# A change to a kernel

A Trainium2 kernel in raw Bass. Each change is traced through the code before it is run; then its result is given, and at the end why.

## The inputs

The reference program's inputs, by name, type and shape:

~~~text
L0_attn_x: float32 [16, 256, 128]
L0_attn_W: float32 [128, 512]
L0_attn_b: float32 [512]
L0_attn_input_bias: float32 [128]
L0_attn_scale: float32 [128]
L0_ffn_rW1: float32 [64, 128]
L0_ffn_rb1: float32 [64]
L0_ffn_ln_g: float32 [64]
L0_ffn_ln_b: float32 [64]
L0_ffn_rW2: float32 [8, 64]
L0_ffn_rb2: float32 [8]
L0_ffn_qW: float32 [8, 128, 128]
L0_ffn_qb: float32 [8, 128]
L0_ffn_kW: float32 [8, 128, 128]
L0_ffn_kb: float32 [8, 128]
L0_ffn_vW: float32 [8, 128, 128]
L0_ffn_vb: float32 [8, 128]
L0_ffn_oW: float32 [8, 128, 128]
L0_ffn_ob: float32 [8, 128]
~~~

## The kernel

This version passes the check below. Parts that the changes do not touch are left out, as marked.

~~~python
import concourse.bass as bass
from concourse import mybir
from contextlib import ExitStack
fp32 = mybir.dt.float32
bf16 = mybir.dt.bfloat16
ALU = mybir.AluOpType
ACT = mybir.ActivationFunctionType
AX = mybir.AxisListType
B, T, D = 16, 256, 128
TILES = B * T // 128
GROUPS = TILES // 4
GT = 4 * 128
NE, H, DH = 8, 16, 8
R = D // 2
PAIRS = H // 2
UNITS = 2 * PAIRS
CAP = 10.0
SCALE = float(DH) ** -0.5
BELOW = -3.0e38
def xlstm_moe_attention(nc, x, W, b4, ib, scale, rW1, rb1, ln_g, ln_b, rW2, rb2,
                        qW, qb, kW, kb, vW, vb, oW, ob, out):
    ctx = ExitStack()
    with ctx:
        def sb(name, shape, dt=fp32):
            return ctx.enter_context(nc.sbuf_tensor(name, shape, dt))
        def ps(name, shape):
            return ctx.enter_context(nc.psum_tensor(name, shape, fp32))
        def sem(name):
            return ctx.enter_context(nc.semaphore(name))
        w_gates = sb("w_gates", [128, 4 * D])
        b_gates = sb("b_gates", [128, 4])
        b_in = sb("b_in", [128, 1])
        b_ti = sb("b_ti", [128, 1])
        b_no = sb("b_no", [128, 1])
        scale_bc = sb("scale_bc", [128, D])
        rw1 = sb("rw1", [128, R])
        rw2 = sb("rw2", [2 * R, 2 * NE])
        rb1_bc = sb("rb1_bc", [128, R])
        lng_bc = sb("lng_bc", [128, R])
        lnb_bc = sb("lnb_bc", [128, R])
        rb2_bc = sb("rb2_bc", [128, NE])
# ... lines 42 to 45 left out
        q_b = sb("q_b", [128, PAIRS])
        k_b = sb("k_b", [128, PAIRS])
        v_b = sb("v_b", [128, H * NE * DH])
        ob_w = sb("ob_w", [NE, D])
# ... lines 50 to 56 left out
        xs = sb("xs", [128, TILES * D])
# ... lines 58 to 69 left out
        g_z = sb("g_z", [128, T])
# ... lines 71 to 73 left out
        s_f = sb("s_f", [128, T])
        s_i = sb("s_i", [128, T])
        i_z = sb("i_z", [128, T])
        run_n = sb("run_n", [128, T])
        run_c = sb("run_c", [128, T])
# ... lines 79 to 105 left out
        oh = sb("oh", [128, 4 * NE])
        diff = sb("diff", [128, 2])
        ediff = sb("ediff", [128, 2])
        gsum = sb("gsum", [128, 2])
        g_e = sb("g_e", [128, 2 * 2 * NE])
        oh_w = sb("oh_w", [128, 4 * 128])
        g_w = sb("g_w", [128, 2 * 128])
# ... lines 113 to 125 left out
        ps_t = [ps(f"ps_t{i}", [128, 512]) for i in range(2)]
        ps_v = ps("ps_v", [128, 512])
        ps_m = ps("ps_m", [128, 512])
        names = """x_in w_in w_small zero ident_ready consts b_ready tail_zero
        stats1 mv1_ready ve1_ready rs1_ready xn_ready xn_ps xnT_ready fi_ps r_ready a_ready fi_ready oz_ps oz_ready
        i_ready ea_ready ln_ready f_ready m_ready df_sum df_ready di_ready sf_ready si_ready iz_ready n_ready c_ready
        ne_ready dn_ready rdn_ready h_ready
# ... lines 133 to 142 left out
        def seq(tab, g, per):
            return tab[:, bass.ds(g * per, per)]
        def bc(ap, n):
            return ap.rearrange("p (a o) -> p a o", o=1).to_broadcast([ap.shape[0], ap.shape[1], n])
        def tile2(ap):
            return ap.rearrange("p (a b) -> p a b", a=2)
        def over_tiles(ap):
# ... lines 150 to 152 left out
        @block.sync
        def _(sp):
            xv = x.rearrange("b (h p) d -> p (b h) d", p=128)
            for c in range(4):
                sp.dma_start(xs[:, c * 1024:(c + 1) * 1024].rearrange("p (a d) -> p a d", a=8),
                             xv[:, c * 8:(c + 1) * 8, :]).then_inc(s["x_in"], 16)
            sp.dma_start(q_w[:, :], qW).then_inc(s["w_in"], 16)
            sp.dma_start(k_w[:, :], kW).then_inc(s["w_in"], 16)
            sp.dma_start(v_w[:, :], vW).then_inc(s["w_in"], 16)
            sp.dma_start(o_w[:, :], oW).then_inc(s["w_in"], 16)
            sp.dma_start(v_b[:, :], vb.to_broadcast([128, H * NE * DH])).then_inc(s["w_in"], 16)
            yv = out.rearrange("b (h p) d -> p (b h) d", p=128)
            with sp.Fori(0, B) as b:
                sp.wait_ge(s["y_ready"], b + 2)
                sp.dma_start(yv[:, bass.ds(2 * b, 2), :], tile2(seq(xs, b, 2 * D))).then_inc(s["y_out"], 16)
            sp.wait_ge(s["y_out"], 16 * B)
        @block.gpsimd
        def _(pool):
            pool.sem_inc(s["osum_ready"], 1)
            pool.memset(ident[:, :], 0.0).then_inc(s["zero"], 1)
            pool.wait_ge(s["zero"], 1)
            pool.affine_select(out=ident[:, :], in_=ident[:, :], compare_op=ALU.not_equal, fill=1.0, base=0,
                               pattern=[[-1, 128]], channel_multiplier=1).then_inc(s["ident_ready"], 1)
            pool.memset(mhalf[:, :], -0.5).then_inc(s["consts"], 1)
            pool.memset(cap[:, :], CAP).then_inc(s["consts"], 1)
            for e in range(NE):
                pool.memset(rev[:, e:e + 1], float(NE - e)).then_inc(s["consts"], 1)
# ... lines 180 to 182 left out
            def rsqrt(dst, src, given, done, q):
                pool.wait_ge(s[given], q + 1)
                pool.tensor_tensor(dst[:, :], src[:, :], mhalf[:, :], ALU.pow).then_inc(s[done], 1)
            def xlstm(sl, q):
                if sl == 2:
                    rsqrt(rs1, ve1, "ve1_ready", "rs1_ready", q)
                if sl == 6:
                    pool.wait_ge(s["fi_ready"], q + 1)
                    pool.tensor_tensor(g_i[:, :], g_i[:, :], cap[:, :].to_broadcast([128, T]), ALU.mult).then_inc(s["i_ready"], 1)
                if sl == 9:
                    pool.wait_ge(s["m_ready"], q + 1)
                    pool.tensor_tensor(d_f[:, :], g_r[:, :], run_m[:, 0:T], ALU.add).then_inc(s["df_sum"], 1)
                    pool.tensor_tensor(d_i[:, :], g_i[:, :], run_m[:, 1:T + 1], ALU.subtract).then_inc(s["di_ready"], 1)
                    pool.wait_ge(s["df_sum"], q + 1)
                    pool.tensor_tensor(d_f[:, :], d_f[:, :], run_m[:, 1:T + 1], ALU.subtract).then_inc(s["df_ready"], 1)
                if sl == 11:
                    pool.wait_ge(s["si_ready"], q + 1)
                    pool.tensor_tensor(i_z[:, :], s_i[:, :], g_z[:, :], ALU.mult).then_inc(s["iz_ready"], 1)
            def routing(sl, q):
                if sl == 2:
                    rsqrt(rms, ms, "ms_ready", "rms_ready", q)
                if sl == 4:
                    rsqrt(rs2, ve2, "ve2_ready", "rs2_ready", q)
                if sl == 7:
                    rsqrt(rs3, ve3, "ve3_ready", "rs3_ready", q)
                if sl == 8:
                    pool.wait_ge(s["hrn_ready"], 2 * q + 2)
                    pool.tensor_tensor(tile2(hr_g[:, :]), tile2(hr_n[:, :]), over_tiles(lng_bc[:, :]), ALU.mult).then_inc(s["hrg_ready"], 1)
                    pool.wait_ge(s["hrg_ready"], q + 1)
                    pool.tensor_tensor(tile2(hr_b[:, :]), tile2(hr_g[:, :]), over_tiles(lnb_bc[:, :]), ALU.add).then_inc(s["hrb_ready"], 1)
            def scaled(b, u):
                n = UNITS * b + u
# ... lines 215 to 219 left out
            def summed(b, p):
# ... lines 221 to 224 left out
                pool.tensor_tensor(o_sum[:, p * T:(p + 1) * T], o_m[:, 0:T], o_m[:, T:2 * T],
                                   ALU.add).then_inc(s["osum_ready"], 1)
            def attention(b, q2, q1):
                last = q2 is None
                for sl in range(2, UNITS + 2):
                    if sl > 2 and sl % 2 == 0:
                        summed(b, (sl - 4) // 2)
                    if sl - 1 < UNITS:
                        scaled(b, sl - 1)
                    elif not last:
                        scaled(b + 1, sl - 1 - UNITS)
                    if q2 is not None:
                        routing(sl, q2)
                    if q1 is not None:
                        xlstm(sl, q1)
                summed(b, PAIRS - 1)
            pool.wait_ge(s["w_small"], 16 * NSMALL)
            for sl in range(2, UNITS + 2):
                xlstm(sl, 0)
            for sl in range(2, UNITS + 2):
                routing(sl, 0)
                xlstm(sl, 1)
            scaled(0, 0)
# ... lines 248 to 251 left out
        @block.scalar
        def _(act):
            act.sem_inc(s["pT_ready"], 2)
            act.wait_ge(s["tail_zero"], 1)
            small = [(w_gates[:, :], W), (b_gates[:, :], b4), (b_in[:, :], ib),
                     (scale_bc[:, :], scale.to_broadcast([128, D])), (rw1[:, :], rW1),
                     (rw2[0:R, 0:NE], rW2), (rw2[R:2 * R, NE:2 * NE], rW2),
                     (rb1_bc[:, :], rb1.to_broadcast([128, R])), (lng_bc[:, :], ln_g.to_broadcast([128, R])),
                     (lnb_bc[:, :], ln_b.to_broadcast([128, R])), (rb2_bc[:, :], rb2.to_broadcast([128, NE])),
                     (q_b[:, :], qb), (k_b[:, :], kb), (ob_w[:, :], ob)]
            assert len(small) == NSMALL
            for dst, src in small:
                act.dma_start(dst, src).then_inc(s["w_small"], 16)
            act.wait_ge(s["w_small"], 16 * NSMALL)
            act.activation(b_ti[:, :], b_in[:, :], ACT.Identity, bias=b_gates[:, 0:1]).then_inc(s["b_ready"], 1)
            act.wait_ge(s["b_ready"], 1)
            act.mul(b_ti[:, :], b_ti[:, :], 1.0 / CAP).then_inc(s["b_ready"], 1)
            act.mul(b_no[:, :], b_gates[:, 2:3], -1.0).then_inc(s["b_ready"], 1)
            act.mul(k_b[:, :], k_b[:, :], SCALE).then_inc(s["b_ready"], 1)
            act.wait_ge(s["b_ready"], 4)
            def xlstm_psum(sl, q):
                if sl == 4:
                    act.wait_ge(s["xn_ps"], q + 1)
                    act.activation(x_nT[:, :], ps_m[:, 0:T], ACT.Copy).then_inc(s["xnT_ready"], 1)
                if sl == 5:
                    act.wait_ge(s["fi_ps"], q + 1)
                    act.activation(g_r[:, :], ps_m[:, 0:T], ACT.Relu, bias=b_gates[:, 1:2])
                    act.activation(g_a[:, :], ps_m[:, 0:T], ACT.Abs, bias=b_gates[:, 1:2]).then_inc(s["a_ready"], 1)
                    act.activation(g_i[:, :], ps_m[:, T:2 * T], ACT.Tanh, bias=b_ti[:, 0:1],
                                   scale=1.0 / CAP).then_inc(s["fi_ready"], 1)
                if sl == 8:
                    act.wait_ge(s["oz_ps"], q + 1)
                    act.activation(g_o[:, :], ps_m[:, 0:T], ACT.Exp, bias=b_no[:, 0:1], scale=-1.0)
                    act.activation(g_z[:, :], ps_m[:, T:2 * T], ACT.Tanh, bias=b_gates[:, 3:4]).then_inc(s["oz_ready"], 1)
            def xlstm_log(sl, q):
                if sl == 7:
                    act.wait_ge(s["ea_ready"], q + 1)
                    act.activation(g_a[:, :], g_a[:, :], ACT.Ln, bias=1.0).then_inc(s["ln_ready"], 1)
            def xlstm_exp(sl, q):
                if sl == 6:
                    act.wait_ge(s["a_ready"], q + 1)
                    act.activation(g_a[:, :], g_a[:, :], ACT.Exp, scale=-1.0).then_inc(s["ea_ready"], 1)
                if sl == 10:
                    act.wait_ge(s["di_ready"], q + 1)
                    act.activation(s_i[:, :], d_i[:, :], ACT.Exp).then_inc(s["si_ready"], 1)
                    act.wait_ge(s["df_ready"], q + 1)
                    act.activation(s_f[:, :], d_f[:, :], ACT.Exp).then_inc(s["sf_ready"], 1)
            def xlstm(sl, q):
                xlstm_psum(sl, q)
                xlstm_log(sl, q)
                xlstm_exp(sl, q)
            def routing(sl, q):
                if sl == 2:
                    act.wait_ge(s["h_ps"], q + 1)
                    for j in range(2):
                        act.activation(sq[:, j * 128:(j + 1) * 128], ps_m[:, j * 128:(j + 1) * 128], ACT.Square,
                                       accum_out=ssq[:, j:j + 1]).then_inc(s["ssq_ready"], 1)
                    act.activation(h_tok[:, :], ps_m[:, 0:T], ACT.Copy).then_inc(s["htok_ready"], 1)
                if sl == 6:
                    act.wait_ge(s["xn2_ps"], q + 1)
                    act.activation(x_hT[:, :], ps_m[:, 0:T], ACT.Copy).then_inc(s["xhT_ready"], 1)
                if sl == 9:
                    act.wait_ge(s["hrT_ps"], q + 1)
                    act.activation(hr_T[:, :], ps_m[:, 0:128], ACT.Relu).then_inc(s["hrT_ready"], 1)
                if sl == 13:
                    act.wait_ge(s["diff_ready"], q + 1)
                    act.activation(ediff[:, :], diff[:, :], ACT.Exp).then_inc(s["ediff_ready"], 1)
                if sl == 15:
                    act.wait_ge(s["gT_ps"], q + 1)
                    act.activation(g_T[:, :], ps_m[0:NE, 0:T], ACT.Copy).then_inc(s["gT_ready"], 1)
                if sl == 14:
                    if later(q):
                        act.wait_ge(s["v_ps"], PAIRS * q)
                    act.activation(x_cur[:, :], x_hT[:, :], ACT.Copy).then_inc(s["xcur_ready"], 1)
            def exps(b, u):
                n = UNITS * b + u
                act.wait_ge(s["negmax_ready"], n + 1)
                for c in range(4):
                    act.activation(prob[u % 4][:, c * T:(c + 1) * T], ps_s[u % 2][:, c * T:(c + 1) * T], ACT.Exp,
                                   bias=negmax[:, (u % 4) * 4 + c:(u % 4) * 4 + c + 1],
                                   accum_out=den[:, (u % 4) * 4 + c:(u % 4) * 4 + c + 1]).then_inc(s["probs_ready"], 1)
            def to_sbuf(b, u, h):
                n = UNITS * b + u
                act.wait_ge(s["pT_ps"], 2 * n + 1 + h)
                act.activation(probT[u % 2][:, h * 512:(h + 1) * 512], ps_t[h][:, :], ACT.Copy).then_inc(s["pT_ready"], 1)
            def attention(b, q2, q1):
                for sl in range(2, UNITS + 2):
                    to_sbuf(b, sl - 2, 0)
                    if q2 is not None:
                        routing(sl, q2)
                    if q1 is not None:
                        xlstm_psum(sl, q1)
                    to_sbuf(b, sl - 2, 1)
                    if q1 is not None:
                        xlstm_log(sl, q1)
                    if sl < UNITS:
                        exps(b, sl)
                    elif q2 is not None:
                        exps(b + 1, sl - UNITS)
                    if q1 is not None:
                        xlstm_exp(sl, q1)
            for sl in range(2, UNITS + 2):
                xlstm(sl, 0)
            for sl in range(2, UNITS + 2):
                routing(sl, 0)
                xlstm(sl, 1)
            exps(0, 0)
# ... lines 359 to 364 left out
        def _(dve):
            dve.sem_inc(s["y_ready"], 1)
            dve.sem_inc(s["om_ready"], 1)
            dve.memset(rw2[:, :], 0.0).then_inc(s["tail_zero"], 1)
            def moments(st, mv, ve, src, width, n_stats, n_mv, n_ve, q):
                for j in range(2):
# ... lines 371 to 377 left out
            def x_tiles(q):
                return [xs[:, bass.ds(q * 2 * D + j * D, D)] for j in range(2)]
            def xlstm(sl, q):
                if sl == 2:
                    moments(st1, mv1, ve1, x_tiles(q), D, "stats1", "mv1_ready", "ve1_ready", q)
                if sl == 3:
                    dve.wait_ge(s["rs1_ready"], q + 1)
                    for j in range(2):
                        dve.tensor_scalar(x_n[:, j * D:(j + 1) * D], x_tiles(q)[j], mv1[:, 2 * j:2 * j + 1],
                                          rs1[:, j:j + 1], ALU.subtract, ALU.mult).then_inc(s["xn_ready"], 1)
                if sl == 8:
                    dve.wait_ge(s["ln_ready"], q + 1)
                    dve.scalar_tensor_tensor(g_r[:, :], g_r[:, :], -1.0, g_a[:, :], ALU.mult,
                                             ALU.subtract).then_inc(s["f_ready"], 1)
                    dve.wait_ge(s["i_ready"], q + 1)
                    dve.wait_ge(s["f_ready"], q + 1)
                    dve.tensor_tensor_scan(run_m[:, 1:T + 1], g_r[:, :], g_i[:, :], 0.0, ALU.add,
                                           ALU.max).then_inc(s["m_ready"], 1)
                if sl == 11:
                    dve.wait_ge(s["sf_ready"], q + 1)
                    dve.tensor_tensor_scan(run_n[:, :], s_f[:, :], s_i[:, :], 0.0, ALU.mult, ALU.add).then_inc(s["n_ready"], 1)
                if sl == 12:
                    dve.wait_ge(s["n_ready"], q + 1)
                    dve.tensor_scalar(run_n[:, :], run_n[:, :], 1e-6, None, ALU.add).then_inc(s["ne_ready"], 1)
                    dve.wait_ge(s["iz_ready"], q + 1)
                    dve.tensor_tensor_scan(run_c[:, :], s_f[:, :], i_z[:, :], 0.0, ALU.mult, ALU.add).then_inc(s["c_ready"], 1)
                    dve.wait_ge(s["ne_ready"], q + 1)
                    dve.wait_ge(s["oz_ready"], q + 1)
                    dve.scalar_tensor_tensor(dn[:, :], g_o[:, :], 1.0, run_n[:, :], ALU.add, ALU.mult).then_inc(s["dn_ready"], 1)
                if 13 <= sl < 17:
                    k = sl - 13
                    if k == 0:
                        dve.wait_ge(s["dn_ready"], q + 1)
                    dve.reciprocal(rdn[:, k * 64:(k + 1) * 64], dn[:, k * 64:(k + 1) * 64]).then_inc(s["rdn_ready"], 1)
                if sl == 17:
                    dve.wait_ge(s["c_ready"], q + 1)
                    dve.wait_ge(s["rdn_ready"], 4 * q + 4)
                    dve.tensor_tensor(hid[:, :], run_c[:, :], rdn[:, :], ALU.mult).then_inc(s["h_ready"], 1)
            steps = [0]
            def choose(rank, q):
                def step(ins):
                    steps[0] += 1
                    ins.then_inc(s["top"], 1)
                    dve.wait_ge(s["top"], TOP_STEPS * q + steps[0])
                lg3, eq3 = tile2(lg[:, :]), tile2(eq[:, :])
                o = tile2(oh[:, rank * 2 * NE:(rank + 1) * 2 * NE])
# ... lines 424 to 429 left out
                step(dve.tensor_tensor(o, eq3, bc(hit[:, :], NE), ALU.is_equal))
                if rank == 0:
                    step(dve.scalar_tensor_tensor(lg3, o, BELOW, lg3, ALU.mult, ALU.add))
            def gates(q):
                def step(ins):
                    steps[0] += 1
                    ins.then_inc(s["top"], 1)
                    dve.wait_ge(s["top"], TOP_STEPS * q + steps[0])
                steps[0] = 11
                g = [gate[:, bass.ds(r * TILES + 2 * q, 2)] for r in range(2)]
                dve.wait_ge(s["ediff_ready"], q + 1)
                step(dve.tensor_scalar(gsum[:, :], ediff[:, :], 1.0, None, ALU.add))
                step(dve.reciprocal(gsum[:, :], gsum[:, :]))
                dve.tensor_scalar(g[0], gsum[:, :], 1.0, None, ALU.mult)
                step(dve.tensor_tensor(g[1], ediff[:, :], gsum[:, :], ALU.mult))
                for r in range(2):
                    step(dve.tensor_tensor(tile2(g_e[:, r * 2 * NE:(r + 1) * 2 * NE]),
                                           tile2(oh[:, r * 2 * NE:(r + 1) * 2 * NE]), bc(g[r], NE), ALU.mult))
                assert steps[0] == TOP_STEPS
                dve.tensor_tensor(tile2(g_w[:, :])[:, :, 0:NE], tile2(g_e[:, 0:2 * NE]), tile2(g_e[:, 2 * NE:4 * NE]),
                                  ALU.add).then_inc(s["gw_ready"], 1)
            def routing(sl, q):
                if sl == 2:
                    dve.wait_ge(s["ssq_ready"], 2 * q + 2)
                    dve.tensor_scalar(ms[:, :], ssq[:, :], 1.0 / D, 1e-8, ALU.mult, ALU.add).then_inc(s["ms_ready"], 1)
                if sl == 3:
                    dve.wait_ge(s["htok_ready"], q + 1)
                    dve.wait_ge(s["rms_ready"], q + 1)
                    for j in range(2):
                        h_j = h_tok[:, j * D:(j + 1) * D]
                        dve.scalar_tensor_tensor(h_j, h_j, rms[:, j:j + 1], scale_bc[:, :], ALU.mult,
                                                 ALU.mult).then_inc(s["h3_ready"], 1)
                    dve.wait_ge(s["h3_ready"], 2 * q + 2)
                    dve.tensor_tensor(seq(xs, q, 2 * D), seq(xs, q, 2 * D), h_tok[:, :], ALU.add).then_inc(s["x1_ready"], 1)
                if sl == 4:
                    dve.wait_ge(s["x1_ready"], q + 1)
                    moments(st2, mv2, ve2, x_tiles(q), D, "stats2", "mv2_ready", "ve2_ready", q)
                if sl == 5:
                    dve.wait_ge(s["rs2_ready"], q + 1)
                    for j in range(2):
                        dve.tensor_scalar(x_n2[:, j * D:(j + 1) * D], x_tiles(q)[j], mv2[:, 2 * j:2 * j + 1],
                                          rs2[:, j:j + 1], ALU.subtract, ALU.mult).then_inc(s["xn2_ready"], 1)
                if sl == 7:
                    dve.wait_ge(s["hr_ps"], q + 1)
                    dve.tensor_tensor(tile2(hr[:, :]), tile2(ps_m[:, 0:2 * R]), over_tiles(rb1_bc[:, :]),
                                      ALU.add).then_inc(s["hr_ready"], 1)
                    dve.wait_ge(s["hr_ready"], q + 1)
                    moments(st3, mv3, ve3, [hr[:, j * R:(j + 1) * R] for j in range(2)], R, "stats3", "mv3_ready", "ve3_ready", q)
                if sl == 8:
# ... lines 479 to 491 left out
                if sl == 12:
                    for c in range(4):
                        src = oh[:, c * NE:(c + 1) * NE].rearrange("p (o e f) -> p o e f", o=1, f=1)
                        dst = oh_w[:, c * 128:(c + 1) * 128].rearrange("p (h e d) -> p h e d", h=2, e=NE)
                        dve.tensor_copy(dst, src.to_broadcast([128, 2, NE, DH])).then_inc(s["ohw_ready"], 1)
                if sl == 13:
                    dve.wait_ge(s["mask_ps"], q + 1)
                    dve.tensor_scalar(seq(mask, q, 2 * T), ps_m[:, :], 1.0, None, ALU.mult).then_inc(s["mask_ready"], 1)
                if sl == 14:
                    gates(q)
                if sl == 16:
                    dve.wait_ge(s["ob_ps"], q + 1)
                    dve.tensor_tensor(seq(xs, q, 2 * D), seq(xs, q, 2 * D), ps_m[:, 0:2 * D], ALU.add).then_inc(s["ob_ready"], 1)
            def qk_evac(b, p):
                n = PAIRS * b + p
                if p == 0:
                    dve.wait_ge(s["mask_ready"], b + 1)
                dve.wait_ge(s["qk_ps"], n + 1)
                qp = ps_m[:, 0:T].rearrange("p (o t) -> p o t", o=1).to_broadcast([128, 2, T])
                dve.scalar_tensor_tensor(tile2(q_m[p % 2][:, :]), qp, q_b[:, p:p + 1], tile2(seq(mask, b, 2 * T)),
                                         ALU.add, ALU.mult).then_inc(s["q_ready"], 1)
                dve.tensor_scalar(k_m[p % 2][:, :], ps_m[:, T:2 * T], SCALE, k_b[:, p:p + 1],
                                  ALU.mult, ALU.add).then_inc(s["k_ready"], 1)
            def v_evac(b, p):
                n = PAIRS * b + p
                dve.wait_ge(s["v_ps"], n + 1)
                dve.tensor_tensor(tile2(v_m[p % 4][:, :]), tile2(ps_m[:, 0:2 * 128]),
                                  over_tiles(v_b[:, p * 128:(p + 1) * 128]), ALU.add).then_inc(s["v_ready"], 1)
            def maxes(b, u):
                n = UNITS * b + u
                dve.wait_ge(s["scores_ready"], n + 1)
                dve.tensor_reduce(negmax[:, (u % 4) * 4:(u % 4) * 4 + 4],
                                  ps_s[u % 2][:, :].rearrange("p (c k) -> p c k", c=4), AX.X, ALU.max,
                                  negate=True).then_inc(s["negmax_ready"], 1)
# ... lines 526 to 533 left out
            def masked(b, p):
                n = PAIRS * b + p
                dve.wait_ge(s["pv_ps"], 2 * n + 2)
                dve.wait_ge(s["osum_ready"], n + 1)
                dve.tensor_tensor(o_m[:, :], ps_v[:, :], seq(mask, b, 2 * T), ALU.mult).then_inc(s["om_ready"], 1)
            def attention(b, q2, q1):
                last = q2 is None
                for sl in range(2, UNITS + 2):
                    if sl - 1 < UNITS:
                        factors(b, sl - 1)
                    elif not last:
                        factors(b + 1, sl - 1 - UNITS)
                    if q2 is not None:
                        routing(sl, q2)
                    if sl < UNITS:
                        maxes(b, sl)
                    elif not last:
                        maxes(b + 1, sl - UNITS)
                    p = sl // 2 + 1
                    evac = qk_evac if sl % 2 == 0 else v_evac
                    if p < PAIRS:
                        evac(b, p)
                    elif not last:
                        evac(b + 1, p - PAIRS)
                    if sl % 2 == 1:
                        masked(b, (sl - 2) // 2)
                    if q1 is not None:
                        xlstm(sl, q1)
                dve.wait_ge(s["out_ps"], b + 2)
                dve.tensor_tensor(seq(xs, b, 2 * D), ps_m[:, 0:2 * D], seq(xs, b, 2 * D), ALU.add).then_inc(s["y_ready"], 1)
            dve.wait_ge(s["x_in"], 16 * 4)
            dve.wait_ge(s["w_small"], 16 * NSMALL)
            dve.wait_ge(s["consts"], 12)
            for sl in range(2, UNITS + 2):
                xlstm(sl, 0)
            for sl in range(2, UNITS + 2):
                routing(sl, 0)
                xlstm(sl, 1)
            dve.wait_ge(s["w_in"], 16 * 5)
            dve.wait_ge(s["b_ready"], 4)
            qk_evac(0, 0)
            v_evac(0, 0)
            maxes(0, 0)
# ... lines 577 to 585 left out
        def _(pe):
            pe.sem_inc(s["out_ps"], 1)
            pe.wait_ge(s["ident_ready"], 1)
            pe.wait_ge(s["w_small"], 16 * NSMALL)
            def xlstm(sl, q, alone):
                if sl == 4:
                    pe.wait_ge(s["xn_ready"], 2 * q + 2)
                    if alone and q == 1:
                        pe.wait_ge(s["htok_ready"], 1)
                    for j in range(2):
                        last = pe.transpose(ps_m[:, j * 128:(j + 1) * 128], x_n[:, j * 128:(j + 1) * 128], ident[:, :])
                    last.then_inc(s["xn_ps"], 1)
                if sl == 5:
                    pe.wait_ge(s["xnT_ready"], q + 1)
                    pe.matmul(ps_m[:, 0:T], w_gates[:, D:2 * D], x_nT[:, :], start=True, stop=True)
                    pe.matmul(ps_m[:, T:2 * T], w_gates[:, 0:D], x_nT[:, :], start=True, stop=True).then_inc(s["fi_ps"], 1)
                if sl == 8:
                    pe.wait_ge(s["fi_ready"], q + 1)
                    if alone and q == 1:
                        pe.wait_ge(s["hr_ready"], 1)
                    pe.matmul(ps_m[:, 0:T], w_gates[:, 2 * D:3 * D], x_nT[:, :], start=True, stop=True)
                    pe.matmul(ps_m[:, T:2 * T], w_gates[:, 3 * D:4 * D], x_nT[:, :], start=True, stop=True).then_inc(s["oz_ps"], 1)
            def routing(sl, q, alone):
                if sl == 2:
                    pe.wait_ge(s["h_ready"], q + 1)
                    for j in range(2):
                        last = pe.transpose(ps_m[:, j * 128:(j + 1) * 128], hid[:, j * 128:(j + 1) * 128], ident[:, :])
                    last.then_inc(s["h_ps"], 1)
                if sl == 6:
                    pe.wait_ge(s["xn2_ready"], 2 * q + 2)
                    if alone:
                        pe.wait_ge(s["fi_ready"], 2)
                    for j in range(2):
                        last = pe.transpose(ps_m[:, j * 128:(j + 1) * 128], x_n2[:, j * 128:(j + 1) * 128], ident[:, :])
                    last.then_inc(s["xn2_ps"], 1)
                if sl == 7:
                    pe.wait_ge(s["xhT_ready"], q + 1)
                    for j in range(2):
                        last = pe.matmul(ps_m[:, j * R:(j + 1) * R], x_hT[:, j * 128:(j + 1) * 128], rw1[:, :], start=True, stop=True)
                    last.then_inc(s["hr_ps"], 1)
                if sl == 9:
                    pe.wait_ge(s["hrb_ready"], q + 1)
                    if alone:
                        pe.wait_ge(s["oz_ready"], 2)
                    pe.transpose(ps_m[:, 0:128], hr_b[:, :], ident[:, :]).then_inc(s["hrT_ps"], 1)
                if sl == 10:
                    pe.wait_ge(s["hrT_ready"], q + 1)
                    pe.matmul(ps_m[:, 0:2 * NE], hr_T[:, :], rw2[:, :], start=True, stop=True).then_inc(s["lg_ps"], 1)
                if sl == 13:
                    pe.wait_ge(s["ohw_ready"], 4 * q + 4)
                    for c in range(4):
                        last = pe.transpose(ps_m[:, c * 128:(c + 1) * 128], oh_w[:, c * 128:(c + 1) * 128], ident[:, :])
                    last.then_inc(s["mask_ps"], 1)
                if sl == 15:
                    pe.wait_ge(s["gw_ready"], q + 1)
                    if alone:
                        pe.wait_ge(s["mask_ready"], 1)
                    for j in range(2):
                        last = pe.transpose(ps_m[:, j * 128:(j + 1) * 128], g_w[:, j * 128:(j + 1) * 128], ident[:, :])
                    last.then_inc(s["gT_ps"], 1)
                if sl == 16:
                    pe.wait_ge(s["gT_ready"], q + 1)
                    for j in range(2):
                        last = pe.matmul(ps_m[:, j * D:(j + 1) * D], g_T[:, j * 128:(j + 1) * 128], ob_w[:, :], start=True, stop=True)
                    last.then_inc(s["ob_ps"], 1)
            routing_read = {2: "htok_ready", 6: "xhT_ready", 7: "hr_ready", 9: "hrT_ready", 10: "lg_ready",
                            13: "mask_ready", 15: "gT_ready", 16: "ob_ready"}
            xlstm_read = {4: "xnT_ready", 5: "fi_ready", 8: "oz_ready"}
            def qk_proj(b, p):
                pe.matmul(ps_m[:, 0:T], q_w[:, p * 128:(p + 1) * 128], x_cur[:, :], start=True, stop=True)
                pe.matmul(ps_m[:, T:2 * T], k_w[:, p * 128:(p + 1) * 128], x_cur[:, :], start=True,
                          stop=True).then_inc(s["qk_ps"], 1)
            def v_proj(b, p):
                pe.wait_ge(s["k_ready"], PAIRS * b + p + 1)
                for c in range(2):
                    last = pe.matmul(ps_m[:, c * 128:(c + 1) * 128], x_cur[:, c * 128:(c + 1) * 128],
# ... lines 662 to 710 left out
            def attention(b, q2, q1):
                last = q2 is None
                for sl in range(2, UNITS + 2):
                    p = sl // 2 + 1
                    n = PAIRS * b + p
                    routes, runs = q2 is not None and sl in routing_read, q1 is not None and sl in xlstm_read
                    to_keys(b, sl - 2)
                    if sl == 2:
                        pe.wait_ge(s["y_ready"], b + 1)
                    elif routes or runs or (sl % 2 == 0 and (p <= PAIRS or not last)):
                        pe.wait_ge(s["v_ready" if sl % 2 == 0 else "k_ready"], n if sl % 2 == 0 else n + 1)
                    if routes:
                        routing(sl, q2, False)
                    if runs:
                        xlstm(sl, q1, False)
                    if sl < UNITS:
                        scores(b, sl)
                    elif not last:
                        scores(b + 1, sl - UNITS)
                    if routes:
                        pe.wait_ge(s[routing_read[sl]], q2 + 1)
                    if runs:
                        pe.wait_ge(s[xlstm_read[sl]], q1 + 1)
                    proj = qk_proj if sl % 2 == 0 else v_proj
                    if p < PAIRS:
                        proj(b, p)
                    elif not last:
                        if sl == UNITS - 2:
                            pe.wait_ge(s["xcur_ready"], q2 + 1)
                        proj(b + 1, p - PAIRS)
                    values(b, sl - 2)
                if not last:
                    pe.wait_ge(s["v_ready"], PAIRS * (b + 1) + 2)
                project(b)
            for sl in range(2, UNITS + 2):
                xlstm(sl, 0, True)
            for sl in range(2, UNITS + 2):
                if sl == 2:
                    pe.wait_ge(s["oz_ready"], 1)
                routing(sl, 0, True)
                xlstm(sl, 1, True)
            pe.wait_ge(s["w_in"], 16 * 5)
            pe.wait_ge(s["xcur_ready"], 1)
            pe.wait_ge(s["ob_ready"], 1)
            qk_proj(0, 0)
            v_proj(0, 0)
# ... lines 757 to 763 left out
                attention(b, b + 1, b + 2)
            attention(B - 2, B - 1, None)
            attention(B - 1, None, None)
NSMALL = 14
TOP_STEPS = 16
def kernel(**inputs):
    import numpy as np
# ... lines 771 to 789 left out
    args = [nc.dram_tensor("in_" + k, v.shape, mybir.dt.from_np(v.dtype), kind="ExternalInput").ap()
            for k, v in arrays.items()]
    out = nc.dram_tensor("out_0", (B, T, D), fp32, kind="ExternalOutput").ap()
# ... lines 793 to 796 left out
~~~

## The check

Each version is built for the chip and then run in the instruction-level simulator with its race detector on. The run must end, and the outputs must be finite and agree with the reference within bounds. A version can fail by a data race, a semaphore race, a deadlock, NaN or inf, wrong values, a read of memory that it has not written, or a refusal by the build. The simulator fills memory that was never written with NaN and refuses most reads of bytes that still belong to an earlier tile. The race detector takes semaphore waits and drains, with what follows from them, as order. Queue order serves between TensorE's matmuls and transposes, except in the row-tile case below; on another engine it does not order a compute instruction's write after an earlier compute instruction's read, whatever the distance. It also counts as data races, when nothing orders them, two engines on one PSUM bank and 32-partition quadrant, reads included; two matmuls from different row tiles of one tiling mode into one bank and quadrant; and two Pool instructions in which different Q7 cores both read or both write the same 16 partitions, the cores being counted from each operand's start partition. A wait on an engine's compute instruction covers its earlier compute instructions. Most reads of SBUF or PSUM bytes last written under another tensor's name are refused, padding included.

## Change 1, to the kernel above

~~~diff
--- before.py
+++ after.py
@@ -126,7 +126,7 @@
         ps_t = [ps(f"ps_t{i}", [128, 512]) for i in range(2)]
         ps_v = ps("ps_v", [128, 512])
         ps_m = ps("ps_m", [128, 512])
-        names = """x_in w_in w_small zero ident_ready consts b_ready tail_zero
+        names = """x_in x_first w_in w_first w_small kb_ready zero ident_ready consts b_ready tail_zero
         stats1 mv1_ready ve1_ready rs1_ready xn_ready xn_ps xnT_ready fi_ps r_ready a_ready fi_ready oz_ps oz_ready
         i_ready ea_ready ln_ready f_ready m_ready df_sum df_ready di_ready sf_ready si_ready iz_ready n_ready c_ready
         ne_ready dn_ready rdn_ready h_ready
@@ -153,14 +153,24 @@
         @block.sync
         def _(sp):
             xv = x.rearrange("b (h p) d -> p (b h) d", p=128)
-            for c in range(4):
-                sp.dma_start(xs[:, c * 1024:(c + 1) * 1024].rearrange("p (a d) -> p a d", a=8),
-                             xv[:, c * 8:(c + 1) * 8, :]).then_inc(s["x_in"], 16)
+            sp.dma_start(xs[:, 0:4 * D].rearrange("p (a d) -> p a d", a=4), xv[:, 0:4, :]).then_inc(s["x_first"], 16)
+            small = [(scale_bc[:, :], scale.to_broadcast([128, D])), (rw1[:, :], rW1),
+                     (rb1_bc[:, :], rb1.to_broadcast([128, R])), (lng_bc[:, :], ln_g.to_broadcast([128, R])),
+                     (lnb_bc[:, :], ln_b.to_broadcast([128, R])), (rb2_bc[:, :], rb2.to_broadcast([128, NE])),
+                     (q_b[:, :], qb), (k_b[:, :], kb), (ob_w[:, :], ob)]
+            assert len(small) + 2 == NSMALL
+            for dst, src in small:
+                sp.dma_start(dst, src).then_inc(s["w_small"], 16)
+            sp.wait_ge(s["tail_zero"], 1)
+            sp.dma_start(rw2[0:R, 0:NE], rW2).then_inc(s["w_small"], 16)
+            sp.dma_start(rw2[R:2 * R, NE:2 * NE], rW2).then_inc(s["w_small"], 16)
             sp.dma_start(q_w[:, :], qW).then_inc(s["w_in"], 16)
             sp.dma_start(k_w[:, :], kW).then_inc(s["w_in"], 16)
             sp.dma_start(v_w[:, :], vW).then_inc(s["w_in"], 16)
+            sp.dma_start(v_b[:, :], vb.to_broadcast([128, H * NE * DH])).then_inc(s["w_in"], 16)
             sp.dma_start(o_w[:, :], oW).then_inc(s["w_in"], 16)
-            sp.dma_start(v_b[:, :], vb.to_broadcast([128, H * NE * DH])).then_inc(s["w_in"], 16)
+            sp.dma_start(xs[:, 4 * D:16 * D].rearrange("p (a d) -> p a d", a=12), xv[:, 4:16, :]).then_inc(s["x_in"], 16)
+            sp.dma_start(xs[:, 16 * D:].rearrange("p (a d) -> p a d", a=TILES - 16), xv[:, 16:, :]).then_inc(s["x_in"], 16)
             yv = out.rearrange("b (h p) d -> p (b h) d", p=128)
             with sp.Fori(0, B) as b:
                 sp.wait_ge(s["y_ready"], b + 2)
@@ -195,8 +205,8 @@
                     pool.tensor_tensor(d_i[:, :], g_i[:, :], run_m[:, 1:T + 1], ALU.subtract).then_inc(s["di_ready"], 1)
                     pool.wait_ge(s["df_sum"], q + 1)
                     pool.tensor_tensor(d_f[:, :], d_f[:, :], run_m[:, 1:T + 1], ALU.subtract).then_inc(s["df_ready"], 1)
-                if sl == 11:
-                    pool.wait_ge(s["si_ready"], q + 1)
+                if sl == 12:
+                    pool.wait_ge(s["oz_ready"], q + 1)
                     pool.tensor_tensor(i_z[:, :], s_i[:, :], g_z[:, :], ALU.mult).then_inc(s["iz_ready"], 1)
             def routing(sl, q):
                 if sl == 2:
@@ -238,9 +248,9 @@
                     if q1 is not None:
                         xlstm(sl, q1)
                 summed(b, PAIRS - 1)
-            pool.wait_ge(s["w_small"], 16 * NSMALL)
             for sl in range(2, UNITS + 2):
                 xlstm(sl, 0)
+            pool.wait_ge(s["w_small"], 16 * NSMALL)
             for sl in range(2, UNITS + 2):
                 routing(sl, 0)
                 xlstm(sl, 1)
@@ -252,23 +262,15 @@
         @block.scalar
         def _(act):
             act.sem_inc(s["pT_ready"], 2)
-            act.wait_ge(s["tail_zero"], 1)
-            small = [(w_gates[:, :], W), (b_gates[:, :], b4), (b_in[:, :], ib),
-                     (scale_bc[:, :], scale.to_broadcast([128, D])), (rw1[:, :], rW1),
-                     (rw2[0:R, 0:NE], rW2), (rw2[R:2 * R, NE:2 * NE], rW2),
-                     (rb1_bc[:, :], rb1.to_broadcast([128, R])), (lng_bc[:, :], ln_g.to_broadcast([128, R])),
-                     (lnb_bc[:, :], ln_b.to_broadcast([128, R])), (rb2_bc[:, :], rb2.to_broadcast([128, NE])),
-                     (q_b[:, :], qb), (k_b[:, :], kb), (ob_w[:, :], ob)]
-            assert len(small) == NSMALL
-            for dst, src in small:
-                act.dma_start(dst, src).then_inc(s["w_small"], 16)
-            act.wait_ge(s["w_small"], 16 * NSMALL)
+            act.dma_start(w_gates[:, :], W).then_inc(s["w_first"], 16)
+            act.dma_start(b_gates[:, :], b4).then_inc(s["w_first"], 16)
+            act.dma_start(b_in[:, :], ib).then_inc(s["w_first"], 16)
+            act.wait_ge(s["w_first"], 16 * 3)
             act.activation(b_ti[:, :], b_in[:, :], ACT.Identity, bias=b_gates[:, 0:1]).then_inc(s["b_ready"], 1)
             act.wait_ge(s["b_ready"], 1)
             act.mul(b_ti[:, :], b_ti[:, :], 1.0 / CAP).then_inc(s["b_ready"], 1)
             act.mul(b_no[:, :], b_gates[:, 2:3], -1.0).then_inc(s["b_ready"], 1)
-            act.mul(k_b[:, :], k_b[:, :], SCALE).then_inc(s["b_ready"], 1)
-            act.wait_ge(s["b_ready"], 4)
+            act.wait_ge(s["b_ready"], 3)
             def xlstm_psum(sl, q):
                 if sl == 4:
                     act.wait_ge(s["xn_ps"], q + 1)
@@ -279,15 +281,14 @@
                     act.activation(g_a[:, :], ps_m[:, 0:T], ACT.Abs, bias=b_gates[:, 1:2]).then_inc(s["a_ready"], 1)
                     act.activation(g_i[:, :], ps_m[:, T:2 * T], ACT.Tanh, bias=b_ti[:, 0:1],
                                    scale=1.0 / CAP).then_inc(s["fi_ready"], 1)
-                if sl == 8:
+                if sl == 11:
                     act.wait_ge(s["oz_ps"], q + 1)
                     act.activation(g_o[:, :], ps_m[:, 0:T], ACT.Exp, bias=b_no[:, 0:1], scale=-1.0)
                     act.activation(g_z[:, :], ps_m[:, T:2 * T], ACT.Tanh, bias=b_gates[:, 3:4]).then_inc(s["oz_ready"], 1)
-            def xlstm_log(sl, q):
+            def xlstm_sbuf(sl, q):
                 if sl == 7:
                     act.wait_ge(s["ea_ready"], q + 1)
                     act.activation(g_a[:, :], g_a[:, :], ACT.Ln, bias=1.0).then_inc(s["ln_ready"], 1)
-            def xlstm_exp(sl, q):
                 if sl == 6:
                     act.wait_ge(s["a_ready"], q + 1)
                     act.activation(g_a[:, :], g_a[:, :], ACT.Exp, scale=-1.0).then_inc(s["ea_ready"], 1)
@@ -298,8 +299,7 @@
                     act.activation(s_f[:, :], d_f[:, :], ACT.Exp).then_inc(s["sf_ready"], 1)
             def xlstm(sl, q):
                 xlstm_psum(sl, q)
-                xlstm_log(sl, q)
-                xlstm_exp(sl, q)
+                xlstm_sbuf(sl, q)
             def routing(sl, q):
                 if sl == 2:
                     act.wait_ge(s["h_ps"], q + 1)
@@ -313,10 +313,10 @@
                 if sl == 9:
                     act.wait_ge(s["hrT_ps"], q + 1)
                     act.activation(hr_T[:, :], ps_m[:, 0:128], ACT.Relu).then_inc(s["hrT_ready"], 1)
-                if sl == 13:
+                if sl == 12:
                     act.wait_ge(s["diff_ready"], q + 1)
                     act.activation(ediff[:, :], diff[:, :], ACT.Exp).then_inc(s["ediff_ready"], 1)
-                if sl == 15:
+                if sl == 16:
                     act.wait_ge(s["gT_ps"], q + 1)
                     act.activation(g_T[:, :], ps_m[0:NE, 0:T], ACT.Copy).then_inc(s["gT_ready"], 1)
                 if sl == 14:
@@ -343,15 +343,15 @@
                         xlstm_psum(sl, q1)
                     to_sbuf(b, sl - 2, 1)
                     if q1 is not None:
-                        xlstm_log(sl, q1)
+                        xlstm_sbuf(sl, q1)
                     if sl < UNITS:
                         exps(b, sl)
                     elif q2 is not None:
                         exps(b + 1, sl - UNITS)
-                    if q1 is not None:
-                        xlstm_exp(sl, q1)
             for sl in range(2, UNITS + 2):
                 xlstm(sl, 0)
+            act.wait_ge(s["w_small"], 16 * NSMALL)
+            act.mul(k_b[:, :], k_b[:, :], SCALE).then_inc(s["kb_ready"], 1)
             for sl in range(2, UNITS + 2):
                 routing(sl, 0)
                 xlstm(sl, 1)
@@ -399,11 +399,12 @@
                 if sl == 12:
                     dve.wait_ge(s["n_ready"], q + 1)
                     dve.tensor_scalar(run_n[:, :], run_n[:, :], 1e-6, None, ALU.add).then_inc(s["ne_ready"], 1)
-                    dve.wait_ge(s["iz_ready"], q + 1)
-                    dve.tensor_tensor_scan(run_c[:, :], s_f[:, :], i_z[:, :], 0.0, ALU.mult, ALU.add).then_inc(s["c_ready"], 1)
                     dve.wait_ge(s["ne_ready"], q + 1)
                     dve.wait_ge(s["oz_ready"], q + 1)
                     dve.scalar_tensor_tensor(dn[:, :], g_o[:, :], 1.0, run_n[:, :], ALU.add, ALU.mult).then_inc(s["dn_ready"], 1)
+                if sl == 14:
+                    dve.wait_ge(s["iz_ready"], q + 1)
+                    dve.tensor_tensor_scan(run_c[:, :], s_f[:, :], i_z[:, :], 0.0, ALU.mult, ALU.add).then_inc(s["c_ready"], 1)
                 if 13 <= sl < 17:
                     k = sl - 13
                     if k == 0:
@@ -430,24 +431,26 @@
                 step(dve.tensor_tensor(o, eq3, bc(hit[:, :], NE), ALU.is_equal))
                 if rank == 0:
                     step(dve.scalar_tensor_tensor(lg3, o, BELOW, lg3, ALU.mult, ALU.add))
-            def gates(q):
+            def gates(part, q):
                 def step(ins):
                     steps[0] += 1
                     ins.then_inc(s["top"], 1)
                     dve.wait_ge(s["top"], TOP_STEPS * q + steps[0])
-                steps[0] = 11
+                steps[0] = 11 if part == 0 else 14
                 g = [gate[:, bass.ds(r * TILES + 2 * q, 2)] for r in range(2)]
-                dve.wait_ge(s["ediff_ready"], q + 1)
-                step(dve.tensor_scalar(gsum[:, :], ediff[:, :], 1.0, None, ALU.add))
-                step(dve.reciprocal(gsum[:, :], gsum[:, :]))
-                dve.tensor_scalar(g[0], gsum[:, :], 1.0, None, ALU.mult)
-                step(dve.tensor_tensor(g[1], ediff[:, :], gsum[:, :], ALU.mult))
-                for r in range(2):
-                    step(dve.tensor_tensor(tile2(g_e[:, r * 2 * NE:(r + 1) * 2 * NE]),
-                                           tile2(oh[:, r * 2 * NE:(r + 1) * 2 * NE]), bc(g[r], NE), ALU.mult))
-                assert steps[0] == TOP_STEPS
-                dve.tensor_tensor(tile2(g_w[:, :])[:, :, 0:NE], tile2(g_e[:, 0:2 * NE]), tile2(g_e[:, 2 * NE:4 * NE]),
-                                  ALU.add).then_inc(s["gw_ready"], 1)
+                if part == 0:
+                    dve.wait_ge(s["ediff_ready"], q + 1)
+                    step(dve.tensor_scalar(gsum[:, :], ediff[:, :], 1.0, None, ALU.add))
+                    step(dve.reciprocal(gsum[:, :], gsum[:, :]))
+                    dve.tensor_scalar(g[0], gsum[:, :], 1.0, None, ALU.mult)
+                    step(dve.tensor_tensor(g[1], ediff[:, :], gsum[:, :], ALU.mult))
+                else:
+                    for r in range(2):
+                        step(dve.tensor_tensor(tile2(g_e[:, r * 2 * NE:(r + 1) * 2 * NE]),
+                                               tile2(oh[:, r * 2 * NE:(r + 1) * 2 * NE]), bc(g[r], NE), ALU.mult))
+                    assert steps[0] == TOP_STEPS
+                    dve.tensor_tensor(tile2(g_w[:, :])[:, :, 0:NE], tile2(g_e[:, 0:2 * NE]), tile2(g_e[:, 2 * NE:4 * NE]),
+                                      ALU.add).then_inc(s["gw_ready"], 1)
             def routing(sl, q):
                 if sl == 2:
                     dve.wait_ge(s["ssq_ready"], 2 * q + 2)
@@ -459,9 +462,9 @@
                         h_j = h_tok[:, j * D:(j + 1) * D]
                         dve.scalar_tensor_tensor(h_j, h_j, rms[:, j:j + 1], scale_bc[:, :], ALU.mult,
                                                  ALU.mult).then_inc(s["h3_ready"], 1)
+                if sl == 4:
                     dve.wait_ge(s["h3_ready"], 2 * q + 2)
                     dve.tensor_tensor(seq(xs, q, 2 * D), seq(xs, q, 2 * D), h_tok[:, :], ALU.add).then_inc(s["x1_ready"], 1)
-                if sl == 4:
                     dve.wait_ge(s["x1_ready"], q + 1)
                     moments(st2, mv2, ve2, x_tiles(q), D, "stats2", "mv2_ready", "ve2_ready", q)
                 if sl == 5:
@@ -498,8 +501,10 @@
                     dve.wait_ge(s["mask_ps"], q + 1)
                     dve.tensor_scalar(seq(mask, q, 2 * T), ps_m[:, :], 1.0, None, ALU.mult).then_inc(s["mask_ready"], 1)
                 if sl == 14:
-                    gates(q)
-                if sl == 16:
+                    gates(0, q)
+                if sl == 15:
+                    gates(1, q)
+                if sl == 17:
                     dve.wait_ge(s["ob_ps"], q + 1)
                     dve.tensor_tensor(seq(xs, q, 2 * D), seq(xs, q, 2 * D), ps_m[:, 0:2 * D], ALU.add).then_inc(s["ob_ready"], 1)
             def qk_evac(b, p):
@@ -545,32 +550,37 @@
                         factors(b + 1, sl - 1 - UNITS)
                     if q2 is not None:
                         routing(sl, q2)
+                    if q1 is not None and sl == 3:
+                        xlstm(sl, q1)
+                    p = sl // 2 + 1
+                    evac = qk_evac if sl % 2 == 0 else v_evac
+                    if sl == UNITS + 1 and not last:
+                        evac(b + 1, p - PAIRS)
                     if sl < UNITS:
                         maxes(b, sl)
                     elif not last:
                         maxes(b + 1, sl - UNITS)
-                    p = sl // 2 + 1
-                    evac = qk_evac if sl % 2 == 0 else v_evac
                     if p < PAIRS:
                         evac(b, p)
-                    elif not last:
+                    elif not last and sl != UNITS + 1:
                         evac(b + 1, p - PAIRS)
                     if sl % 2 == 1:
                         masked(b, (sl - 2) // 2)
-                    if q1 is not None:
+                    if q1 is not None and sl != 3:
                         xlstm(sl, q1)
                 dve.wait_ge(s["out_ps"], b + 2)
                 dve.tensor_tensor(seq(xs, b, 2 * D), ps_m[:, 0:2 * D], seq(xs, b, 2 * D), ALU.add).then_inc(s["y_ready"], 1)
-            dve.wait_ge(s["x_in"], 16 * 4)
-            dve.wait_ge(s["w_small"], 16 * NSMALL)
+            dve.wait_ge(s["x_first"], 16)
             dve.wait_ge(s["consts"], 12)
             for sl in range(2, UNITS + 2):
                 xlstm(sl, 0)
+            dve.wait_ge(s["w_small"], 16 * NSMALL)
             for sl in range(2, UNITS + 2):
                 routing(sl, 0)
                 xlstm(sl, 1)
+            dve.wait_ge(s["x_in"], 16 * 2)
             dve.wait_ge(s["w_in"], 16 * 5)
-            dve.wait_ge(s["b_ready"], 4)
+            dve.wait_ge(s["kb_ready"], 1)
             qk_evac(0, 0)
             v_evac(0, 0)
             maxes(0, 0)
@@ -586,7 +596,7 @@
         def _(pe):
             pe.sem_inc(s["out_ps"], 1)
             pe.wait_ge(s["ident_ready"], 1)
-            pe.wait_ge(s["w_small"], 16 * NSMALL)
+            pe.wait_ge(s["w_first"], 16 * 3)
             def xlstm(sl, q, alone):
                 if sl == 4:
                     pe.wait_ge(s["xn_ready"], 2 * q + 2)
@@ -599,10 +609,10 @@
                     pe.wait_ge(s["xnT_ready"], q + 1)
                     pe.matmul(ps_m[:, 0:T], w_gates[:, D:2 * D], x_nT[:, :], start=True, stop=True)
                     pe.matmul(ps_m[:, T:2 * T], w_gates[:, 0:D], x_nT[:, :], start=True, stop=True).then_inc(s["fi_ps"], 1)
-                if sl == 8:
+                if sl == 11:
                     pe.wait_ge(s["fi_ready"], q + 1)
                     if alone and q == 1:
-                        pe.wait_ge(s["hr_ready"], 1)
+                        pe.wait_ge(s["lg_ready"], 1)
                     pe.matmul(ps_m[:, 0:T], w_gates[:, 2 * D:3 * D], x_nT[:, :], start=True, stop=True)
                     pe.matmul(ps_m[:, T:2 * T], w_gates[:, 3 * D:4 * D], x_nT[:, :], start=True, stop=True).then_inc(s["oz_ps"], 1)
             def routing(sl, q, alone):
@@ -625,32 +635,32 @@
                     last.then_inc(s["hr_ps"], 1)
                 if sl == 9:
                     pe.wait_ge(s["hrb_ready"], q + 1)
-                    if alone:
-                        pe.wait_ge(s["oz_ready"], 2)
                     pe.transpose(ps_m[:, 0:128], hr_b[:, :], ident[:, :]).then_inc(s["hrT_ps"], 1)
                 if sl == 10:
                     pe.wait_ge(s["hrT_ready"], q + 1)
                     pe.matmul(ps_m[:, 0:2 * NE], hr_T[:, :], rw2[:, :], start=True, stop=True).then_inc(s["lg_ps"], 1)
                 if sl == 13:
                     pe.wait_ge(s["ohw_ready"], 4 * q + 4)
+                    if alone:
+                        pe.wait_ge(s["oz_ready"], 2)
                     for c in range(4):
                         last = pe.transpose(ps_m[:, c * 128:(c + 1) * 128], oh_w[:, c * 128:(c + 1) * 128], ident[:, :])
                     last.then_inc(s["mask_ps"], 1)
-                if sl == 15:
+                if sl == 16:
                     pe.wait_ge(s["gw_ready"], q + 1)
                     if alone:
                         pe.wait_ge(s["mask_ready"], 1)
                     for j in range(2):
                         last = pe.transpose(ps_m[:, j * 128:(j + 1) * 128], g_w[:, j * 128:(j + 1) * 128], ident[:, :])
                     last.then_inc(s["gT_ps"], 1)
-                if sl == 16:
+                if sl == 17:
                     pe.wait_ge(s["gT_ready"], q + 1)
                     for j in range(2):
                         last = pe.matmul(ps_m[:, j * D:(j + 1) * D], g_T[:, j * 128:(j + 1) * 128], ob_w[:, :], start=True, stop=True)
                     last.then_inc(s["ob_ps"], 1)
             routing_read = {2: "htok_ready", 6: "xhT_ready", 7: "hr_ready", 9: "hrT_ready", 10: "lg_ready",
-                            13: "mask_ready", 15: "gT_ready", 16: "ob_ready"}
-            xlstm_read = {4: "xnT_ready", 5: "fi_ready", 8: "oz_ready"}
+                            13: "mask_ready", 16: "gT_ready", 17: "ob_ready"}
+            xlstm_read = {4: "xnT_ready", 5: "fi_ready", 11: "oz_ready"}
             def qk_proj(b, p):
                 pe.matmul(ps_m[:, 0:T], q_w[:, p * 128:(p + 1) * 128], x_cur[:, :], start=True, stop=True)
                 pe.matmul(ps_m[:, T:2 * T], k_w[:, p * 128:(p + 1) * 128], x_cur[:, :], start=True,
@@ -744,6 +754,7 @@
                 project(b)
             for sl in range(2, UNITS + 2):
                 xlstm(sl, 0, True)
+            pe.wait_ge(s["w_small"], 16 * NSMALL)
             for sl in range(2, UNITS + 2):
                 if sl == 2:
                     pe.wait_ge(s["oz_ready"], 1)
@@ -764,7 +775,7 @@
                 attention(b, b + 1, b + 2)
             attention(B - 2, B - 1, None)
             attention(B - 1, None, None)
-NSMALL = 14
+NSMALL = 11
 TOP_STEPS = 16
 def kernel(**inputs):
     import numpy as np
~~~

### Trace

1. Hunks in order.
 - Names: adds `x_first`, `w_first`, `kb_ready`.
 - SP: `xs` load split 4/12/16 tiles (`x_first` 1, `x_in` 2); nine small loads move here, plus two `rw2` loads behind `tail_zero`; `v_b` and `o_w` swap.
 - Pool: `i_z` product goes from slot 11 to 12 and waits `oz_ready` instead of `si_ready`; the `w_small` wait moves below xlstm(·,0).
 - ACT: three gate loads on `w_first`; `b_ready` target 3; `k_b` scaling later, on `kb_ready`; o/z evacuation 8→11; `xlstm_log` and `xlstm_exp` merged ahead of `exps`; `ediff` 13→12; `g_T` 15→16.
 - DVE: `run_c` scan 12→14; `gates` split over 14 and 15; `x1` add 3→4; `ob` add 16→17; `attention` reordered at slots 3 and 17; initial waits moved.
 - PE: first load wait is `w_first`; o/z matmuls 8→11; `gT` 15→16, `ob` 16→17; prologue guards changed; read tables updated; later `w_small` wait.
 - `NSMALL` is 11.

2. Load counts. `small` has scale, rW1, rb1, ln_g, ln_b, rb2, qb, kb, ob = 9, plus two `rw2` = 11, so 176 increments meet `16 * NSMALL`. `w_first` gets 48, `w_in` 80, `x_in` 32. Every wait asks for the full sum, so partial DMA completions cannot satisfy one early, which is the hazard the Trainium skill's DMA page describes for shared semaphores. `xs` ranges 0:4D, 4D:16D and 16D: cover 32 tiles without overlap.

3. Is anything read before its load? Prologue xlstm(·,0) and xlstm(·,1) use `xs` tiles 0–3, covered by `x_first`; routing(0) writes tiles 0–1. Tile 4 is first needed for q=2 in attention(0,1,2), after `dve.wait_ge(s["x_in"], 16 * 2)`. `w_gates`, `b_gates` and `b_in` are read by ACT and PE after `w_first` 48. `rw1`, `rw2`, `ob_w`, `scale_bc`, `lng_bc` and the rest, but for `q_b` and `k_b`, belong to routing; each of DVE, Pool and PE waits `w_small` between its two prologue loops. The `rw2` memset is DVE's first data instruction, and SP waits `tail_zero` before both `rw2` loads. `k_b` is scaled after ACT's `w_small` wait and read after DVE's `kb_ready` 1.

4. Did Pool's early `w_small` wait protect `mhalf` or `cap`? No: those are Pool memsets on `consts`. `rsqrt` waits `ve1_ready`, which DVE raises after `dve.wait_ge(s["consts"], 12)`; that carries the order.

5. ACT startup: Identity makes `b_ready` 1, the two muls 2 and 3; the wait is 3. The fourth increment is gone and DVE no longer waits on it. Counts agree.

6. `i_z = s_i * g_z` lost its `si_ready` wait. ACT raises `si_ready` in slot 10 and `oz_ready` in slot 11, both for q; a wait on an ACT instruction covers its earlier ones, so `oz_ready` q+1 orders both operands. WAR: Pool rewrites `i_z` for q+1 in slot 12 after `m_ready` q+2, raised by a DVE scan later than the slot 14 scan of q that read it. `s_i` and `s_f` are rewritten after `di_ready`/`df_ready`, which follow that same `m_ready`. `g_o` and `g_z` at ACT slot 11 come after ACT's `di_ready` wait in slot 10, hence after Pool's and DVE's reads of the previous pass.

7. `run_c` at slot 14: `iz_ready` comes from Pool slot 12; slot 17 waits `c_ready`. Its old reader `hid` is followed through `h_ready`, PE, `h_ps`, ACT, `ssq_ready` back to DVE in slot 2. The `dn` operation needs `ne_ready` and `oz_ready`, both still waited.

8. Prologue use of `ps_m` by PE (one bank).
 - q=0: slot 5 waits `xnT_ready`, slot 11 waits `fi_ready` 1, then routing waits `oz_ready` 1.
 - Second loop: slot 4 waits `htok_ready` 1; 5 `xnT_ready` 2; 6 `fi_ready` 2; 7 `xhT_ready`; 9 `hrb_ready`, which lies beyond DVE's `hr` read; 10 `hrT_ready`; 11 `lg_ready` 1; 13 `oz_ready` 2; 16 `mask_ready` 1; 17 `gT_ready`; then `ob_ready` 1 before `qk_proj(0, 0)`.
 - With o/z out of slot 8, the removed `oz_ready` wait at slot 9 has nothing left to guard. The `lg_ready` increment is in left-out lines, but `routing_read` already waits it at q2+1.

9. Same bank in attention. Slot 11, p=6: PE waits `k_ready` 8b+7, raised by `qk_evac(b,6)` in DVE slot 10; `oz_ready` q1+1 is waited before `v_proj`. Slot 15 no longer routes; is its wait missing? `v_proj` itself waits `k_ready` 8b+9. Slot 16 waits `v_ready` 8b+9, raised by `v_evac(b+1,0)` in slot 15. Slot 17 waits `k_ready` 8b+10, then `ob_ready` before `v_proj(b+1,1)`. Slot 8 falls to the `v_ready` 8b+5 wait, from DVE slot 7. `project` follows `v_ready` 8b+10.

10. Can slot 17 hang? DVE waits `ob_ps`, then `v_ps`, then does `maxes(b+1,1)`. PE issues the ob matmuls, scores, waits `ob_ready`, then `v_proj`. Scores' printed neighbours need only earlier exps; its body is left out. ACT slot 17 performs both `to_sbuf` calls before `exps(b+1,1)`, so `values(b,15)` and `masked(b,7)` are not behind that exp. `gT_ready` comes from ACT slot 16 before `exps(b+1,0)`; PE needs no later ACT work for it.

11. Can ACT's earlier log/exp hang? Slot 10 waits Pool slot 9, which needs DVE slot 8 and `scaled(b,8)`, hence `exps(b,8)` in ACT slot 8. `ediff` at slot 12 waits `diff_ready`, which lies in left-out routing lines ahead of the printed slot 12 block; DVE at that point needs no ACT result beyond slot 11. DVE slot 3's earlier `x_n` waits `rs1_ready` from Pool slot 2, whose inputs DVE produced in slot 2. No cycle appears.

12. `gates`: part 0 runs 12, 13, 14; part 1 starts at 14 and ends at 16, the asserted `TOP_STEPS`. The unstepped write of `g[0]` precedes the step on `g[1]`, whose wait covers it. `ediff` is rewritten only after a later `diff_ready`, which follows DVE's reads. `g_T` is read by PE in slot 17 and rewritten after the next `gT_ps`.

13. The `x1` add keeps its `h3_ready` 2q+2 wait in slot 4, and `moments` keeps `x1_ready`. `v_m[1]`, written earlier in slot 17, was last read for pair 5; `masked` at slot 13 has waited `pv_ps` for it.

14. Last trips: attention(14,15,None) routes q=15 through slots 16 and 17 with the same waits; attention(15,None,None) skips them and `evac` at slot 17 is guarded by `not last`.

15. Weighing: no fault found in the printed lines. The riskiest new access is Pool's read of `s_i` without `si_ready`, closed by `pool.wait_ge(s["oz_ready"], q + 1)` with ACT's order of slots 10 and 11. The remaining doubt is the left-out bodies. The forecast is a pass.

Verdict before the run: it passes the check (chance of passing: 88 in 100).

### Result

The version passed the check.

## Why change 1 passed

A near version read memory that it had not written, or went out of bounds:

~~~text
RuntimeError: Attempt to read data for sbuf tensor g_z (id: 46) accessed memory that's uninitialized
~~~

From that version to this one:

~~~diff
--- before.py
+++ after.py
@@ -207,5 +207,5 @@
                     pool.tensor_tensor(d_f[:, :], d_f[:, :], run_m[:, 1:T + 1], ALU.subtract).then_inc(s["df_ready"], 1)
                 if sl == 12:
-                    pool.wait_ge(s["si_ready"], q + 1)
+                    pool.wait_ge(s["oz_ready"], q + 1)
                     pool.tensor_tensor(i_z[:, :], s_i[:, :], g_z[:, :], ALU.mult).then_inc(s["iz_ready"], 1)
             def routing(sl, q):
~~~

The easiest break is Pool's product `i_z = s_i * g_z`. The change moves the Activation engine's `g_o`/`g_z` evacuation from slot 8 to slot 11, behind the `s_i` exponential of slot 10. In the earlier kernel `si_ready` was raised after that slot 8 evacuation, so by the check's rule that a wait on an instruction covers the engine's earlier ones, it covered `g_z` too. After the move, `si_ready` q+1 covers `s_i` only. `oz_ready` is now the later increment, so `pool.wait_ge(s["oz_ready"], q + 1)` covers both operands. The slot number 12 on Pool orders nothing across engines; only waits do.

The near version differs in that single line: it kept `si_ready`. Its message names `g_z` as uninitialized; that fits the first pass, q=0, where Pool can multiply before any Tanh has written `g_z`. The message names the tensor but not the reader; the product is the only printed reader of `g_z`, and the only line that differs is the wait in front of it. On the second pass, q=1 in the prologue, the same gap would allow stale or racing `g_z` (not run).

On a chip. No chip run of this version is shown, and a pass in the simulator leaves that open.

The trace in hindsight. The forecast was right. Step 6 decided it: it set `si_ready` in slot 10 against `oz_ready` in slot 11 and drew the cover of both `s_i` and `g_z` from that order; step 15 named the same product's read of `s_i` as the riskiest, while the near version failed on `g_z`. Step 10 (the `scores` body), step 11 (`scaled`, and where `diff_ready` is raised) and step 8 (the `lg_ready` increment) rested partly on left-out lines. The pass settles those doubts for the simulator: the run ended, without deadlock or a reported race on `ps_m`.

To carry over. When a producer is moved later on its engine, list every consumer that was covered only by a wait on a later instruction of that engine, and check that the semaphore it now waits on is raised at or after the moved write.
